# A change to a kernel

A Trainium2 kernel in raw Bass. Each change is traced through the code before it is run; then its result is given, and at the end why.

## The inputs

From the reference program:

~~~python
kernel_name = 'mk_macaron_d1_jaxref_r8_90f061'
~~~

The reference program's inputs, by name, type and shape:

~~~text
L0_attn_x: float32 [8, 1024, 128]
L0_attn_W_in: float32 [128, 772]
L0_attn_conv_w: float32 [512, 4]
L0_attn_conv_b: float32 [512]
L0_attn_dt_bias: float32 [4]
L0_attn_A_log: float32 [4]
L0_attn_D: float32 [4]
L0_attn_norm_w: float32 [256]
L0_attn_W_out: float32 [256, 128]
L0_ffn_router_w: float32 [8, 128]
L0_ffn_w_gate: float32 [8, 128, 256]
L0_ffn_w_up: float32 [8, 128, 256]
L0_ffn_w_down: float32 [8, 256, 128]
~~~

## The kernel

This version passes the check below. Parts that the changes do not touch are left out, as marked.

~~~python
import concourse.bass as bass
from concourse import mybir
from contextlib import ExitStack
P = 128
D = 128
BATCH, SEQ = 8, 1024
N = BATCH * SEQ
TILES = N // P
E = 8
H = 256
WROW = 4 * H + 2 * D
DOWN = 4 * H
LN_EPS = 1e-5
INNER = 2 * D
HEADS, HD = 4, 64
STATE = 128
# ... lines 17 to 20 left out
CT = SEQ // P
FLOOR = -110.0
# ... lines 23 to 31 left out
AX = mybir.AxisListType
# ... lines 33 to 53 left out
class Chain:
    def __init__(self, eng, sem, base=0):
        self.eng, self.sem, self.base, self.n = eng, sem, base, 0
    def __call__(self, ins):
        ins.then_inc(self.sem, 1)
        self.n += 1
        self.eng.wait_ge(self.sem, self.base + self.n)
def bc(ap, shape):
    return ap.broadcast_to(shape)
def need(eng, sem, count):
    if count > 0:
        eng.wait_ge(sem, count)
def build(nc, io, out):
    ctx = ExitStack()
    with ctx:
        def sb(name, shape, dt=fp32):
            return ctx.enter_context(nc.sbuf_tensor(name, shape, dt))
        def sem(name):
            return ctx.enter_context(nc.semaphore(name))
# ... lines 73 to 78 left out
        x_sb = sb("x_sb", [P, TILES, D])
        xn_sb = sb("xn_sb", [P, TILES, D])
        ident = sb("ident", [P, P])
# ... lines 82 to 88 stand in the diff
        thresh = sb("thresh", [P, MOST])
        tile_no = sb("tile_no", [P, 2 * (MOST + SPARE)])
        zeros = sb("zeros", [P, 4 * D])
        rw_sb = sb("rw_sb", [D, E])
        wc = [sb("wc_high", [D, CONV_K, CONV], f32r), sb("wc_low", [D, CONV_K, CONV], f32r)]
        wz = [sb("wz_high", [D, ZW], f32r), sb("wz_low", [D, ZW], f32r)]
        conv_b = sb("conv_b", [P, CH])
        w_out = sb("w_out", [P, 2, D])
# ... lines 97 to 102 stand in the diff
        w_dram = nc.dram_tensor("w_split", (E * P, WROW), fp32, kind="Internal").ap()
        xd_dram = [nc.dram_tensor(f"x_dispatched{h}", ((2 * (n + SPARE) - 1) * P, D), fp32, kind="Internal").ap()
                   for h, n in enumerate(X_HOMES)]
# ... lines 106 to 110 left out
        def guess(c, r, v):
            c(nc.vector.tensor_scalar(r.bitcast(i32), v.bitcast(i32), -0.5, float(0x5F3759DF), ALU.mult, ALU.add))
        def refine(c, r, v, tmp, times):
            for _ in range(times):
                c(nc.vector.tensor_tensor(tmp, r, r, ALU.mult))
                c(nc.vector.scalar_tensor_tensor(out=tmp, in0=tmp, scalar=-0.5, in1=v, op0=ALU.mult, op1=ALU.mult))
                c(nc.vector.scalar_tensor_tensor(out=r, in0=tmp, scalar=1.5, in1=r, op0=ALU.add, op1=ALU.mult))
        class Norms:
# ... lines 119 to 123 left out
            def __init__(self):
                self.st = sb("ln_stats", [P, CT, 6])
                self.mv = sb("ln_moments", [P, CT, 2])
                self.var = sb("ln_var", [P, CT])
                self.tmp = sb("ln_newton", [P, CT])
                self.rstd = sb("ln_rstd", [P, CT])
                self.shift = sb("ln_shift", [P, CT])
                self.more = sb("ln_rstd_and_one", [P, CT])
# ... lines 132 to 159 left out
            def plus(self, act, b, h, more=None, shift=None):
                more = self.more[:] if more is None else more
# ... lines 162 to 168 left out
        class Turned:
# ... lines 170 to 183 left out
            def high(self, act, b, h, ps):
                act.wait_ge(self.s_tr, 2 * b + h + 1)
                nc.scalar.activation(self.xT[0][:, 4 + 512 * h:516 + 512 * h], ps, ACT.Copy).then_inc(self.s_xh, 1)
            def low(self, dve, b, h, ps):
                dve.wait_ge(self.s_xh, 2 * b + h + 1)
                cols = slice(4 + 512 * h, 516 + 512 * h)
                nc.vector.tensor_tensor(self.xT[1][:, cols], ps, self.xT[0][:, cols].bitcast(fp32),
                                        ALU.subtract).then_inc(self.s_xl, 1)
        turned = Turned()
        class MixerWeights:
            STEPS = CONV_K + 2
            def __init__(self, tb):
                self.w_in = tb("w_in", [D, ZW + CONV])
                self.cw = tb("conv_w_rows", [D, CONV_K, CONV])
                self.scaled = tb("w_scaled", [D, CONV])
# ... lines 199 to 210 left out
            def load_a(self, act):
                act.dma_start(neg_a[:], io["A_log"].partition_broadcast(P)).then_inc(self.s_a_in, 16)
            def start(self, dve):
                self.c = Chain(dve, self.s_chain)
                dve.wait_ge(self.s_in, 16 * 7)
            def split(self, high, low, of):
                self.c(nc.vector.tensor_copy(high, of))
                self.c(nc.vector.tensor_tensor(low, of, high.bitcast(fp32), ALU.subtract))
            def dve(self, dve, step):
                c = self.c
                if step < CONV_K:
                    c(nc.vector.tensor_tensor(self.scaled[:], self.w_in[:, INNER:INNER + CONV], self.cw[:, step, :], ALU.mult))
                    self.split(wc[0][:, step, :], wc[1][:, step, :], self.scaled[:])
                elif step == CONV_K:
                    for to, of in ((slice(0, INNER), slice(0, INNER)), (slice(INNER, ZW), slice(INNER + CONV, ZW + CONV))):
                        self.split(wz[0][:, to], wz[1][:, to], self.w_in[:, of])
# ... lines 227 to 232 stand in the diff
            def exp_a(self, act):
                act.wait_ge(self.s_al, 1)
                nc.scalar.activation(neg_a[:], neg_a[:], ACT.Exp).then_inc(self.s_a, 1)
            def negate_a(self, dve, c):
                dve.wait_ge(self.s_a, 1)
                c(nc.vector.tensor_scalar(neg_a[:], neg_a[:], -1.0, None, ALU.mult))
        class Setup:
# ... lines 240 to 259 left out
            def fill(self, eng, part):
                home, first, end = self.FILLS[part]
                eng.wait_ge(self.s_zero, 1)
                at = first * P
                for n, r in (((end - first) // 4 * 4, 4), ((end - first) % 4, (end - first) % 4)):
                    if n:
                        to = xd_dram[home][at:at + n * P, :].rearrange("(j p r) d -> p j (r d)", p=P, r=r)
                        eng.dma_start(to, bc(zeros[:, 0:r * D].unsqueeze(1), list(to.shape))).then_inc(self.s_fill[part], 16)
                        at += n * P
            def wait_filled(self, eng, part):
                _, first, end = self.FILLS[part]
                eng.wait_ge(self.s_fill[part], 16 * (((end - first) // 4 > 0) + ((end - first) % 4 > 0)))
            def high(self, act, e):
                act.wait_ge(self.s_raw[e // 2], 96)
                w = w_res[:, e, :]
                nc.scalar.activation(w[:, 0:2 * H], w[:, 2 * H:4 * H].bitcast(fp32), ACT.Copy).then_inc(self.s_high, 1)
            def low(self, dve, e):
                dve.wait_ge(self.s_high, e + 1)
                w = w_res[:, e, :]
                nc.vector.tensor_tensor(w[:, 2 * H:4 * H], w[:, 2 * H:4 * H].bitcast(fp32), w[:, 0:2 * H].bitcast(fp32),
                                        ALU.subtract).then_inc(self.s_split, 1)
# ... lines 281 to 283 left out
            def pool(self, pool):
                c = Chain(pool, sem("constants_chain"))
                nc.gpsimd.memset(zeros[:], 0.0).then_inc(self.s_zero, 1)
                nc.gpsimd.memset(ones[:], 1.0)
                nc.gpsimd.memset(ones_bf[:], 1.0)
                nc.gpsimd.memset(ident[:], 0.0)
                c(nc.gpsimd.memset(earlier8[:], 1.0))
                up = dict(pattern=[[1, P]], base=0, channel_multiplier=-1, fill=0.0)
                down = dict(pattern=[[-1, P]], base=0, channel_multiplier=1)
# ... lines 293 to 299 stand in the diff
                                          (tile_no, [[1, 2 * (MOST + SPARE)]], 0)):
                    last = nc.gpsimd.iota(to[:], pattern=pattern, base=base, channel_multiplier=0,
                                          allow_small_or_imprecise_dtypes=True)
                c(last)
                pool.sem_inc(self.s_const, 1)
        gate = sb("gate", [P, 2, TILES])
        gsum = sb("gate_sum", [P, TILES])
        row = [sb("row1", [P, TILES], i32), sb("row2", [P, TILES], i32)]
        expert_of = sb("expert_of", [P, 2 * max(PAIRS1, PAIRS2)], i32)
        cleared = sb("cleared", [P, 1])
# ... lines 310 to 318 left out
        class Combine:
# ... lines 320 to 322 left out
            def __init__(self, tb, layer, groups):
                self.shift = TILES * layer
# ... lines 325 to 340 left out
            def dve(self, dve, t):
# ... lines 342 to 344 left out
                nc.vector.scalar_tensor_tensor(out=x_sb[:, t, :], in0=y[0][:], scalar=gate[:, 0, t:t + 1],
                                               in1=x_sb[:, t, :], op0=ALU.mult, op1=ALU.add).then_inc(self.s_one, 1)
                dve.wait_ge(self.s_one, n + 1)
                nc.vector.scalar_tensor_tensor(out=x_sb[:, t, :], in0=y[1][:], scalar=gate[:, 1, t:t + 1],
                                               in1=x_sb[:, t, :], op0=ALU.mult, op1=ALU.add).then_inc(self.s_both, 1)
        class Router:
# ... lines 351 to 417 left out
            def norm(self, act, k, part, first):
                act.wait_ge(self.s_ms, part + 1)
# ... lines 420 to 432 left out
            def xT_copy(self, act, k, ps):
                need(act, self.s_lg, k - 3)
                act.wait_ge(self.s_tr, k + 1)
                nc.scalar.activation(self.xT[k % 4][:], ps, ACT.Copy).then_inc(self.s_xT, 1)
# ... lines 437 to 531 left out
            def exponential(self, act, groups):
                tiles = slice(groups[0].first, groups[-1].end)
                act.wait_ge(self.s_selb, groups[-1].index + 1)
                nc.scalar.activation(gate[:, :, tiles], self.best[:, :, tiles], ACT.Exp, scale=-1.0).then_inc(self.s_gt, 1)
# ... lines 536 to 568 left out
        class Experts:
            def __init__(self, tag, tb, groups, router, two_banks, first_rows=None):
# ... lines 571 to 587 left out
                self.s_sg = sem(f"{tag}_silu")
# ... lines 589 to 638 left out
            def gate_up(self, pe, i):
# ... lines 640 to 642 left out
                for u in range(self.live(i)):
                    w = self.weights(i, u)
                    to = b_gu[i % 2][:, u * 512:(u + 1) * 512]
                    high, low = self.xh[i % 3][:, u * P:(u + 1) * P], self.xl[i % 3][:, u * P:(u + 1) * P]
# ... lines 647 to 658 left out
            def down(self, pe, i):
# ... lines 660 to 669 left out
            def silu(self, act, i):
# ... lines 671 to 673 left out
                nc.scalar.activation(self.sg[i % 2][:, 0:n, :], b_gu[i % 2][:].rearrange("p (u f) -> p u f", u=2)[:, 0:n, 0:H],
                                     ACT.Silu).then_inc(self.s_sg, 1)
# ... lines 676 to 681 left out
            def x_high(self, act, i):
# ... lines 683 to 685 left out
                nc.scalar.activation(self.xh[i % 3][:, 0:n], b_x[:, 0:n], ACT.Copy).then_inc(self.s_xh, 1)
            def hidden(self, dve, i):
                dve.wait_ge(self.s_sg, i + 1)
# ... lines 689 to 744 left out
        class LastRows:
# ... lines 746 to 751 left out
            def factors(self, dve, ch, r):
                rows, route = slice(CT, 2 * CT), slice(0, CT)
                dve.wait_ge(self.s_q2, CT * BATCH)
                ch(nc.vector.tensor_scalar(r.var[:, rows], self.ssq[:], 1.0 / INNER, LN_EPS, ALU.mult, ALU.add))
                ch(nc.vector.tensor_scalar(r.newton[:, rows], self.ssq2[:], 1.0 / D, None, ALU.mult))
                for j in range(CT):
                    nc.vector.bn_aggr(r.mv[:, j, :], r.st[:, j, :])
                ch(nc.vector.scalar_tensor_tensor(out=r.var[:, rows], in0=r.var[:, rows], scalar=LN_EPS, in1=r.newton[:, rows],
                                                  op0=ALU.mult, op1=ALU.add))
                ch(nc.vector.tensor_scalar(r.var[:, route], r.mv[:, route, 1], LN_EPS, None, ALU.add))
                rsqrt(ch, r.rstd[:, 0:2 * CT], r.var[:, 0:2 * CT], r.newton[:, 0:2 * CT])
                r.shifts(dve, route)
            def finish(self, dve, r):
                dve.wait_ge(norms.s_plus, 2 * BATCH)
                for c in range(CT):
                    t = TILES - CT + c
                    last = nc.vector.scalar_tensor_tensor(out=x_sb[:, t, :], in0=self.ob[:, c, :], scalar=r.rstd[:, CT + c:CT + c + 1],
                                                          in1=x_sb[:, t, :], op0=ALU.mult, op1=ALU.add)
                last.then_inc(self.s_x2, 1)
                dve.wait_ge(self.s_x2, BATCH)
        def mixer(tmp, r, s_w2, setup, first_rows, kept, stored, gates1):
            def tb(name, shape, dt=fp32):
                return tmp.enter_context(nc.sbuf_tensor(name, shape, dt))
            fetched_later = [g for g in LAYER1 if g.first >= SOON]
            combine = Combine(tb, 0, LAYER1)
            xTb = turned.xT
            side = [shared[:, s * SIDE:(s + 1) * SIDE].bitcast(fp32) for s in range(2)]
# ... lines 779 to 793 stand in the diff
            xsd = [tb(f"x_skip{i}", [P, HEADS, HD]) for i in range(2)]
            state = tb("state", [STATE, HEADS, HD])
            y = [tb(f"y{i}", [P, HEADS, HD]) for i in range(2)]
            junk = tb("squares", [P, INNER])
            junk2 = tb("squares2", [P, D])
            yT = tb("yT", [P, INNER])
# ... lines 800 to 808 left out
            stmp = tb("state_decayed", [STATE, HEADS, HD])
            b_acc, b_z, b_seg, b_g, b_tok, b_y, b_up = banks[0:2], banks[2], banks[3], banks[4], banks[5], banks[6], banks[7]
# ... lines 811 to 815 left out
            s_si = sem("m_silu")
            s_sz = sem("m_silu_z")
# ... lines 818 to 829 stand in the diff
            s_x1 = sem("m_x_dt")
            s_xw = sem("m_x_end")
# ... lines 832 to 841 left out
            B = BATCH
# ... lines 843 to 852 left out
            FREE = TILES - 2 * CT + 5
            def turned_y(t):
                return b_up[:, INNER:] if t < FREE else b_acc[t % 2][:, 0:INNER]
# ... lines 856 to 864 left out
            with nc.Block(no_gpsimd_drain=True) as block:
                @block.gpsimd
                def _(pool):
                    def skip(t):
                        pool.wait_ge(s_tc, t + 1)
                        if t >= 2:
# ... lines 871 to 884 stand in the diff
                            r.scatter(pool, GROUP_OF[n // CT], n)
                @block.sync
                def _(sp):
                    setup.fill(sp, 4)
                    setup.fill(sp, 5)
                    def weights(e):
                        sp.dma_start(w_res[:, e, :].bitcast(fp32), w_dram[e * P:(e + 1) * P, :]).then_inc(s_w2, 16)
                    sp.wait_ge(s_mid, TILES - CT)
                    sp.wait_ge(s_y, TILES - CT)
# ... lines 894 to 896 left out
                    for e, read in ((4, s_tk), (5, s_tk), (6, s_g), (7, s_mid)):
                        sp.wait_ge(read, TILES)
                        weights(e)
                @block.tensor
                def _(pe):
# ... lines 902 to 934 left out
                            pe.wait_ge(s_q2, used[1])
                    g_read = [None]
# ... lines 937 to 942 stand in the diff
                        cs = cT[b % 2]
# ... lines 944 to 964 stand in the diff
                                g_bank_free(pe)
                                r.counts(pe, g, b_g[:, 0:g.tiles * E], b_g[:, 384:384 + E])
                                g_read[0] = (r.s_cread, g.index + 1)
                    def mid(t):
                        b, c = divmod(t, CT)
# ... lines 970 to 975 left out
                        if c:
                            pe.matmul(b_y[:, INNER:], cT[b % 2][3][:, c * P:(c + 1) * P],
                                      state[:].rearrange("p h d -> p (h d)"), start=True, stop=True)
                        pe.wait_ge(s_mm, t + 1)
                        for h in range(HEADS):
                            pe.matmul(b_y[:, h * HD:(h + 1) * HD], mm[i][:, h, :], xdt[i][:, h, :], start=True, stop=True)
                        pe.wait_ge(s_xw, t + 1)
                        pe.matmul(b_up[:, 0:INNER], tok[i][:, INNER:INNER + STATE], xw[i][:].rearrange("p h d -> p (h d)"),
                                  start=True, stop=True).then_inc(s_mid, 1)
                    def turn_y(t):
# ... lines 986 to 988 left out
                        else:
                            pe.wait_ge(s_ce, 8 * B)
                            pe.wait_ge(s_yc, t - 1)
                        for k in range(2):
                            last = pe.transpose(turned_y(t)[:, k * P:(k + 1) * P],
                                                y[t % 2][:].rearrange("p h d -> p (h d)")[:, k * P:(k + 1) * P], ident[:])
# ... lines 995 to 1004 left out
                    for g in range(8):
                        conv(0, g)
# ... lines 1007 to 1013 stand in the diff
                        b, c = divmod(t, CT)
                        more = b + 1 < B
                        if t + 1 < TILES:
                            front(t + 1)
                        if c == 5 and b + 2 < B:
                            turn(b + 2)
                        convs = [(b + ahead, g) for ahead, g in CONVS[c] if b + ahead < B and (ahead, g) != EARLY]
# ... lines 1021 to 1027 left out
                        if more and c < ZSTEPS:
# ... lines 1029 to 1036 left out
                        if more and c < ZSTEPS:
# ... lines 1038 to 1046 left out
                        for q in range(ROUTED):
                            h = since(t, q, TURN)
                            if h in (0, 1):
# ... lines 1050 to 1052 left out
                                g_read[0] = (r.s_xT, KS * q + 2 * h + 2)
                    turn_y(TILES - 1)
                    project(TILES - 1)
                @block.scalar
                def _(act):
                    def x_high(b):
                        for h in range(2):
                            act.wait_ge(s_z, CT * b)
                            act.wait_ge(s_cv, 8 * b)
                            turned.high(act, b, h, b_acc[h][:])
# ... lines 1063 to 1070 left out
                    def z_copy(b, c):
                        act.wait_ge(s_z, CT * b + c + 1)
                        nc.scalar.activation(zr[b % 2][:, c, :], b_z[:, 0:ZW], ACT.Copy).then_inc(s_zc, 1)
                    def silus(b):
# ... lines 1075 to 1078 left out
                            last = nc.scalar.activation(cT[b % 2][k][:], cT[b % 2][k][:], ACT.Silu)
                        last.then_inc(s_si, 1)
                        nc.scalar.activation(zr[b % 2][:, :, 0:INNER], zr[b % 2][:, :, 0:INNER], ACT.Silu).then_inc(s_sz, 1)
# ... lines 1082 to 1095 stand in the diff
                        act.wait_ge(s_tk, t + 1)
                        if t >= 2:
                            act.wait_ge(s_mid, t - 1)
                            act.wait_ge(s_xd, t - 1)
                        n = INNER + STATE
                        nc.scalar.activation(tok[i][:, 0:n], b_tok[:, 0:n], ACT.Copy).then_inc(s_tc, 1)
                        if c == 0:
                            if b >= 2:
# ... lines 1104 to 1109 stand in the diff
                        act.wait_ge(s_yt, t + 1)
                        if t >= 1:
                            act.wait_ge(s_o, t)
                        nc.scalar.activation(yT[:], turned_y(t), ACT.Copy).then_inc(s_yc, 1)
# ... lines 1114 to 1119 left out
                    def out_copy(t):
                        b, c = divmod(t, CT)
                        act.wait_ge(s_o, t + 1)
                        nc.scalar.activation(ob[b % 2][:, c, :], b_z[:, 0:D], ACT.Copy)
# ... lines 1124 to 1133 left out
                        if g in (4, 5):
                            act.wait_ge(norms.s_factors, 2)
                            norms.act(act, 1, g - 4)
# ... lines 1137 to 1144 stand in the diff
                    for h in range(2):
                        norms.plus(act, 1, h)
                    conv_copy(1, 2)
                    for t in range(TILES):
                        b, c = divmod(t, CT)
# ... lines 1150 to 1161 stand in the diff
                            z_copy(b + 1, 2 * c)
                        for ahead, g in CONVS[c]:
                            if b + ahead < B:
                                conv_copy(b + ahead, g)
                        if more and c == 5:
# ... lines 1167 to 1169 left out
                        if more and c < ZSTEPS:
                            z_copy(b + 1, 2 * c + 1)
                        for q in range(ROUTED):
                            h = since(t, q, TURN)
                            if h in (0, 1):
                                act.wait_ge(r.s_tr, KS * q + 2 * h + 2)
                                for n in range(2):
                                    r.xT_copy(act, KS * q + 2 * h + n, b_g[:, n * 2 * P:(n + 1) * 2 * P])
                            half = since(t, q, NORM)
                            if half in (0, 1):
# ... lines 1180 to 1187 stand in the diff
                        if b + 2 < B and c in (6, 7):
                            norms.plus(act, b + 2, c - 6, rstd_one[:], shift2[:, 0:CT])
                    y_copy(TILES - 1)
                    out_copy(TILES - 1)
                @block.vector
                def _(dve):
                    ch = Chain(dve, norms.s_chain, norms.chained)
                    rc = Chain(dve, r.s_ch)
                    def residual(t):
# ... lines 1197 to 1199 left out
                        norms.stats(ch, t)
                    def x_low(b):
                        for h in range(2):
                            turned.low(dve, b, h, b_acc[h][:])
                    def dt_raw(b):
# ... lines 1205 to 1207 left out
                        ch(nc.vector.tensor_tensor(d[:], z[:, :, INNER:], bc(dt_bias[:].unsqueeze(1), [P, CT, HEADS]), ALU.add))
                        ch(nc.vector.tensor_scalar(e3[:], d[:], -1.0, None, ALU.mult))
                        nc.vector.tensor_tensor(e1[:], d[:], e3[:], ALU.max).then_inc(s_d0, 1)
                    def dt_end(b):
                        d = dt[b % 2]
                        dve.wait_ge(s_d1, b + 1)
                        ch(nc.vector.tensor_scalar(e3[:], e2[:], 2.0, None, ALU.add))
                        ch(nc.vector.reciprocal(e3[:], e3[:]))
                        ch(nc.vector.tensor_tensor(e2[:], e2[:], e3[:], ALU.mult))
                        ch(nc.vector.tensor_tensor(e1[:], e2[:], e2[:], ALU.mult))
                        ch(nc.vector.tensor_scalar(e3[:], e1[:], 2.0 / 15, None, ALU.mult))
                        for n in (13, 11, 9, 7, 5, 3):
# ... lines 1220 to 1235 stand in the diff
                        hd = [P, HEADS, HD]
# ... lines 1237 to 1244 stand in the diff
                    def after_mid(t):
                        b, c = divmod(t, CT)
                        i = t % 2
                        hd = [P, HEADS, HD]
                        up = b_up[:, 0:INNER].rearrange("p (h d) -> p h d", d=HD)
                        yd, yo = (b_y[:, n * INNER:(n + 1) * INNER].rearrange("p (h d) -> p h d", d=HD) for n in range(2))
                        if c:
                            ch(nc.vector.tensor_tensor(stmp[:], state[:], bc(exs[b % 2][:, 1, c, :].unsqueeze(2), hd), ALU.mult))
                        dve.wait_ge(s_mid, t + 1)
                        if c:
                            nc.vector.tensor_tensor(state[:], stmp[:], up, ALU.add).then_inc(s_st, 1)
# ... lines 1256 to 1261 left out
                        if c:
                            ch(nc.vector.tensor_tensor(y[i][:], yo, bc(exs[b % 2][:, 0, c, :].unsqueeze(2), hd), ALU.mult))
                            ch(nc.vector.tensor_tensor(y[i][:], y[i][:], xsd[i][:], ALU.add))
                            nc.vector.tensor_tensor(y[i][:], y[i][:], yd, ALU.add).then_inc(s_yd, 1)
                        else:
                            nc.vector.tensor_tensor(y[i][:], xsd[i][:], yd, ALU.add).then_inc(s_yd, 1)
                        dve.wait_ge(s_yd, t + 1)
                        dve.wait_ge(s_sz, b + 1)
                        nc.vector.tensor_tensor(y[i][:], y[i][:], zr[b % 2][:, c, 0:INNER].rearrange("p (h d) -> p h d", d=HD),
# ... lines 1271 to 1290 left out
                    def factors(b):
                        low, high = (0 if b else CT), (2 * CT if b < 2 else 3 * CT)
# ... lines 1293 to 1299 left out
                        if b < B:
                            nc.vector.scalar_tensor_tensor(out=shift2[:, 0:high - CT], in0=mv2[:, 0:high - CT, 0], scalar=-1.0,
                                                           in1=rstd3[:, CT:high], op0=ALU.mult, op1=ALU.mult).then_inc(s_fac, 1)
# ... lines 1303 to 1320 left out
                    for t in range(TILES):
# ... lines 1322 to 1326 left out
                        if b + 2 < B and c == 5:
# ... lines 1328 to 1332 left out
                        for q in range(ROUTED):
# ... lines 1334 to 1338 left out
                            if since(t, q, COUNTS) == 0:
                                r.needs(dve, rc, g, b_g[:, 384:384 + E])
                                r.bases(dve, rc, g, b_g[:, 0:g.tiles * E])
# ... lines 1342 to 1347 left out
                        if t + AHEAD < TILES:
# ... lines 1349 to 1351 left out
                        for q in range(ROUTED):
                            if q in LAST_OF and since(t, q, CHOOSE) == 0:
                                r.choose(dve, rc, LAST_OF[q], 1)
# ... lines 1355 to 1361 stand in the diff
                                if since(t, q, STATS[n]) == 0:
                                    at = CT * q + 4 * n
                                    r.stats(dve, rc, range(at, at + 4), CT * q)
                    r.chained = rc.n
                    norms.chained += ch.n
# ... lines 1367 to 1378 left out
        class Placing:
            def __init__(self, r, g, part_first, taken, chosen, stages):
                self.r, self.g, self.part_first, self.taken, self.chosen = r, g, part_first, taken, chosen
                self.stages = stages
                self.bases_read = chosen + stages[BASES]
                self.rows_known = chosen + stages[ROWS2]
                self.known = chosen + stages[TABLE]
            def pe(self, pe, i):
                if i == self.chosen + self.stages[COUNT]:
# ... lines 1388 to 1440 left out
        def first_stage(tmp, mixer_weights, setup):
            def tb(name, shape, dt=fp32):
                return tmp.enter_context(nc.sbuf_tensor(f"f1_{name}", shape, dt))
# ... lines 1444 to 1469 left out
            with nc.Block(no_gpsimd_drain=True) as block:
                @block.sync
                def _(sp):
                    setup.load_x(sp, 0)
                    sp.dma_start(rw_sb[:], io["router_wT"]).then_inc(setup.s_rw, 16)
# ... lines 1475 to 1491 left out
                    sp.wait_ge(setup.s_wst, 16 * E)
                @block.gpsimd
                def _(pool):
                    setup.pool(pool)
                    for g in LAYER1:
                        setup.wait_filled(pool, g.index)
# ... lines 1498 to 1508 left out
                def _(pe):
                    pe.wait_ge(setup.s_const, 1)
                    pe.wait_ge(setup.s_rw, 16)
# ... lines 1512 to 1526 left out
                    for i in range(-3, PAIRS1 + 2):
                        if i == 0:
                            pe.wait_ge(setup.s_split, E)
# ... lines 1530 to 1573 left out
                def _(dve):
                    c = Chain(dve, r.s_ch)
                    ln_chain = Chain(dve, norms.s_chain)
                    def stats(g, at=0):
                        for b in range(g.first // CT, (g.end + CT - 1) // CT):
                            dve.wait_ge(setup.s_x[b], 16)
# ... lines 1580 to 1598 left out
                    dve.wait_ge(setup.s_const, 1)
# ... lines 1600 to 1611 left out
                    for i in range(-3, PAIRS1 + 2):
# ... lines 1613 to 1615 left out
                        if i in STATS:
                            at = late.first + 4 * (i - STATS[0])
                            dve.wait_ge(setup.s_x[at // CT], 16)
# ... lines 1619 to 1652 left out
        def last_stage(tmp, r, s_w2, setup, first_rows, last_rows):
# ... lines 1654 to 1678 left out
            with nc.Block(no_gpsimd_drain=True) as block:
                @block.sync
                def _(sp):
# ... lines 1682 to 1696 left out
                    sp.wait_ge(s_out, 16 * TILES // 2)
                @block.gpsimd
                def _(pool):
                    for part in (4, 5):
                        setup.wait_filled(pool, part)
# ... lines 1702 to 1750 left out
        setup = Setup()
# ... lines 1752 to 1785 left out
~~~

## The check

Each version is built for the chip and then run in the instruction-level simulator with its race detector on. The run must end, and the outputs must be finite and agree with the reference within bounds. A version can fail by a data race, a semaphore race, a deadlock, NaN or inf, wrong values, a read of memory that it has not written, or a refusal by the build. The simulator fills memory that was never written with NaN and refuses most reads of bytes that still belong to an earlier tile. The race detector takes semaphore waits and drains, with what follows from them, as order. Queue order serves between TensorE's matmuls and transposes, except in the row-tile case below; on another engine it does not order a compute instruction's write after an earlier compute instruction's read, whatever the distance. It also counts as data races, when nothing orders them, two engines on one PSUM bank and 32-partition quadrant, reads included; two matmuls from different row tiles of one tiling mode into one bank and quadrant; and two Pool instructions in which different Q7 cores both read or both write the same 16 partitions, the cores being counted from each operand's start partition. A wait on an engine's compute instruction covers its earlier compute instructions. Most reads of SBUF or PSUM bytes last written under another tensor's name are refused, padding included.

## Change 1, to the kernel above

~~~diff
--- before.py
+++ after.py
@@ -82,7 +82,7 @@
         before_bf = sb("before_bf", [P, P], bf16)
         ones_bf = sb("ones_bf", [P, P], bf16)
         upto = sb("upto", [P, P])
-        after = sb("after", [P, P])
+        not_after = sb("not_after", [P, P], bf16)
         ones = sb("ones", [P, P])
         rank8 = sb("rank8", [P, E])
         earlier8 = sb("earlier8", [P, E, E])
@@ -97,6 +97,9 @@
         dt_bias = sb("dt_bias", [P, HEADS])
         neg_a = sb("neg_a", [P, HEADS])
         d_skip = sb("d_skip", [P, HEADS])
+        part = sb("part", [P, 2])
+        head_of = sb("head_of", [P, HEADS])
+        chunk_of = sb("chunk_of", [P, CT])
         SIDE = CH * SEQ + CT * ZW
         shared = sb("shared", [P, 2 * SIDE], f32r)
         w_res = shared[:, 0:E * WROW].rearrange("p (e f) -> p e f", e=E)
@@ -227,6 +230,19 @@
                 else:
                     for k in range(2):
                         c(nc.vector.tensor_scalar(w_out[:, k, :], w_out[:, k, :], self.norm_w[:, k:k + 1], None, ALU.mult))
+                    self.parts()
+            def parts(self):
+                c = self.c
+                c(nc.vector.tensor_scalar(not_after[:], ident[:], -32768.0, None, ALU.mult))
+                low, same = self.scaled[:, 0:32], self.scaled[:, 32:64]
+                c(nc.vector.tensor_tensor(low, ident[:, 32:64], ident[:, 96:128], ALU.add))
+                c(nc.vector.tensor_tensor(same, ident[:, 0:32], ident[:, 64:96], ALU.add))
+                c(nc.vector.tensor_reduce(part[:, 0:1], same, AX.X, ALU.add))
+                c(nc.vector.tensor_reduce(part[:, 1:2], low, AX.X, ALU.add))
+                c(nc.vector.tensor_tensor(part[:, 0:1], part[:, 0:1], part[:, 1:2], ALU.subtract))
+                c(nc.vector.tensor_tensor(same, same, low, ALU.add))
+                c(nc.vector.tensor_reduce(head_of[:], same.rearrange("p (c h) -> p h c", h=HEADS), AX.X, ALU.add))
+                c(nc.vector.tensor_reduce(chunk_of[:], same.rearrange("p (c h) -> p c h", h=HEADS), AX.X, ALU.add))
             def clamp_a(self, dve):
                 dve.wait_ge(self.s_a_in, 16)
                 nc.vector.tensor_scalar(neg_a[:], neg_a[:], 88.0, None, ALU.min).then_inc(self.s_al, 1)
@@ -293,7 +309,6 @@
                 nc.gpsimd.affine_select(out=ident[:], in_=ident[:], compare_op=ALU.not_equal, fill=1.0, **down)
                 nc.gpsimd.affine_select(out=before_bf[:], in_=ones_bf[:], compare_op=ALU.is_gt, **up)
                 nc.gpsimd.affine_select(out=upto[:], in_=ones[:], compare_op=ALU.is_ge, **up)
-                nc.gpsimd.affine_select(out=after[:], in_=ones[:], compare_op=ALU.is_gt, fill=0.0, **down)
                 nc.gpsimd.affine_select(out=earlier8[:], in_=earlier8[:], compare_op=ALU.is_gt,
                                         pattern=[[1, E], [-1, E]], base=0, channel_multiplier=0, fill=0.0)
                 for to, pattern, base in ((rank8, [[-1, E]], E), (thresh, [[P, MOST]], 0),
@@ -779,15 +794,16 @@
             cT = [[side[s][:, k * SEQ:(k + 1) * SEQ] for k in range(CH)] for s in range(2)]
             zr = [side[s][:, CH * SEQ:].rearrange("p (c w) -> p c w", w=ZW) for s in range(2)]
             dt = [tb(f"dt{s}", [P, CT, HEADS]) for s in range(2)]
-            da = [tb(f"da{s}", [P, CT, HEADS]) for s in range(2)]
+            da = tb("da", [P, 4, CT, HEADS])
+            sums_high, sums = zeros[:, 0:P].bitcast(f32r), zeros[:, P:2 * P]
+            chosen = tb("sums_chosen", [P, CT, P], f32r)
+            by_head = tb("sums_by_head", [P, HEADS, P], f32r)
             e1 = tb("softplus_e", [P, CT, HEADS])
             e2 = tb("softplus_s", [P, CT, HEADS])
             e3 = tb("softplus_q", [P, CT, HEADS])
             tok = [tb(f"tok{i}", [P, INNER + STATE]) for i in range(2)]
             exs = [tb(f"chunk_decay{i}", [P, 2, CT, HEADS]) for i in range(2)]
-            dam = [tb(f"da_masked{i}", [P, HEADS, P]) for i in range(2)]
             seg = [tb(f"decay{i}", [P, HEADS, P]) for i in range(2)]
-            gm = tb("g_masked", [P, P])
             mm = [tb(f"mix{i}", [P, HEADS, P]) for i in range(2)]
             xdt = [tb(f"x_dt{i}", [P, HEADS, HD]) for i in range(2)]
             xw = [tb(f"x_end{i}", [P, HEADS, HD]) for i in range(2)]
@@ -818,12 +834,14 @@
             s_d0 = sem("m_dt_raw")
             s_d1 = sem("m_dt_exp")
             s_da = sem("m_da")
-            s_dm = sem("m_da_masked")
+            s_cum = sem("m_sums")
+            s_hc = sem("m_sums_copied")
+            s_rl = sem("m_sums_laid_out")
+            s_lay = sem("m_sums_chain")
             s_xd = sem("m_x_skip")
             s_tk = sem("m_tokens_turned")
             s_tc = sem("m_tokens_copied")
             s_g = sem("m_g")
-            s_gm = sem("m_g_masked")
             s_sg = sem("m_segments")
             s_eg = sem("m_decays")
             s_mm = sem("m_mix")
@@ -871,14 +889,35 @@
                             pool.wait_ge(s_y, t - 1)
                         nc.gpsimd.tensor_tensor(xsd[t % 2][:], tok[t % 2][:, 0:INNER].rearrange("p (h d) -> p h d", d=HD),
                                                 bc(d_skip[:].unsqueeze(2), [P, HEADS, HD]), ALU.mult).then_inc(s_xd, 1)
+                    laid = Chain(pool, s_lay)
+                    def constants():
+                        top, low = slice(0, P // 2), slice(P // 2, P)
+                        nc.gpsimd.tensor_copy(chosen[top], bc(chunk_of[top].unsqueeze(2), [P // 2, CT, P]))
+                        laid(nc.gpsimd.tensor_copy(by_head[low], bc(head_of[low].unsqueeze(2), [P // 2, HEADS, P])))
+                        laid(nc.gpsimd.tensor_scalar(chunk_of[low], chunk_of[low], -1.0, None, ALU.mult))
+                    def lay_out(b):
+                        top, low = slice(0, P // 2), slice(P // 2, P)
+                        pool.wait_ge(s_hc, b + 1)
+                        high = zeros[:, 0:P]
+                        laid(nc.gpsimd.tensor_scalar(high, high, part[:, 0:1], None, ALU.mult))
+                        laid(nc.gpsimd.tensor_tensor(sums[:], sums[:], high, ALU.add))
+                        pool.wait_ge(s_sg, CT * b)
+                        nc.gpsimd.tensor_tensor(chosen[low], bc(sums[low].unsqueeze(1), [P // 2, CT, P]),
+                                                bc(chunk_of[low].unsqueeze(2), [P // 2, CT, P]), ALU.mult)
+                        nc.gpsimd.tensor_tensor(by_head[top], bc(sums[top].unsqueeze(1), [P // 2, HEADS, P]),
+                                                bc(head_of[top].unsqueeze(2), [P // 2, HEADS, P]), ALU.mult).then_inc(s_rl, 1)
                     stored.wait_stored(pool, PAIRS1)
                     for t in range(SOON, AHEAD + 2):
                         pool.wait_ge(s_ce, t - SOON + 1)
                         combine.pool(pool, t)
+                    constants()
+                    lay_out(0)
                     skip(0)
                     for t in range(TILES):
                         if t + 1 < TILES:
                             skip(t + 1)
+                        if t % CT == 6 and t // CT + 1 < B:
+                            lay_out(t // CT + 1)
                         if t + AHEAD + 2 < TILES:
                             combine.pool(pool, t + AHEAD + 2)
                         for n in sends(t):
@@ -937,6 +976,10 @@
                     def g_bank_free(pe):
                         if g_read[0]:
                             pe.wait_ge(*g_read[0])
+                    def running_sums(b):
+                        pe.wait_ge(s_da, b + 1)
+                        pe.matmul(b_tok[:, INNER + STATE:], da[:].rearrange("p k c h -> p (k c h)"), upto[:], start=True, stop=True
+                                  ).then_inc(s_cum, 1)
                     def front(t):
                         b, c = divmod(t, CT)
                         cols = slice(c * P, (c + 1) * P)
@@ -944,21 +987,23 @@
                         pe.wait_ge(s_si, b + 1)
                         if t >= 1:
                             pe.wait_ge(s_eg, t)
-                        pe.wait_ge(s_da, b + 1)
                         for j, k in enumerate((0, 1, 2)):
                             last = pe.transpose(b_tok[:, j * P:(j + 1) * P], cs[k][:, cols], ident[:])
                         if c == 0:
-                            every = da[b % 2][:].rearrange("p c h -> p (c h)")
+                            every = da[:, 0].rearrange("p c h -> p (c h)")
                             at, n = INNER + STATE, CT * HEADS
                             pe.matmul(b_tok[:, at:at + n], upto[:], every, start=True, stop=True)
                             last = pe.matmul(b_tok[:, at + n:at + 2 * n], ones[:], every, start=True, stop=True)
                         last.then_inc(s_tk, 1)
+                        if c == CT - 1 and b + 1 < B:
+                            running_sums(b + 1)
                         g_bank_free(pe)
                         pe.matmul(b_g[:, 0:P], cs[2][:, cols], cs[3][:, cols], start=True, stop=True).then_inc(s_g, 1)
-                        g_read[0] = (s_gm, t + 1)
-                        pe.wait_ge(s_dm, t + 1)
-                        pe.matmul(b_seg[:], after[:], dam[t % 2][:].rearrange("p h i -> p (h i)"), start=True,
-                                  stop=True).then_inc(s_sg, 1)
+                        g_read[0] = (s_mm, t + 1)
+                        pe.wait_ge(s_rl, b + 1)
+                        pe.matmul(b_seg[:], chosen[:, c, :], by_head[:].rearrange("p h i -> p (h i)"), start=True, stop=False)
+                        pe.matmul(b_seg[:].rearrange("p (h i) -> p h i", h=HEADS), before_bf[:],
+                                  bc(not_after[:].unsqueeze(1), [P, HEADS, P]), start=False, stop=True).then_inc(s_sg, 1)
                     def count(t):
                         for q, g in LAST_OF.items():
                             if q < ROUTED and since(t, q, COUNTS) == 0:
@@ -1007,7 +1052,9 @@
                         zdt(0, g)
                     turn(1)
                     conv(1, 0)
+                    running_sums(0)
                     conv(1, 1)
+                    pe.wait_ge(s_hc, 1)
                     front(0)
                     conv(1, 2)
                     for t in range(TILES):
@@ -1082,14 +1129,11 @@
                     def dt_exp(b):
                         act.wait_ge(s_d0, b + 1)
                         nc.scalar.activation(e2[:], e1[:], ACT.Exp, scale=-1.0).then_inc(s_d1, 1)
-                    def mask(t):
-                        b, c = divmod(t, CT)
-                        act.wait_ge(s_da, b + 1)
-                        if t >= 2:
-                            act.wait_ge(s_sg, t - 1)
-                        for h in range(HEADS):
-                            last = nc.scalar.activation(dam[t % 2][:, h, :], upto[:], ACT.Copy, scale=da[b % 2][:, c, h:h + 1])
-                        last.then_inc(s_dm, 1)
+                    def copy_sums(b):
+                        act.wait_ge(s_cum, b + 1)
+                        need(act, s_rl, b)
+                        nc.scalar.activation(sums_high[:], b_tok[:, INNER + STATE:], ACT.Copy)
+                        nc.scalar.activation(sums[:], b_tok[:, INNER + STATE:], ACT.Copy, scale=part[:, 1:2]).then_inc(s_hc, 1)
                     def front(t):
                         i = t % 2
                         b, c = divmod(t, CT)
@@ -1104,6 +1148,8 @@
                                 act.wait_ge(s_y, CT * (b - 1))
                             nc.scalar.activation(exs[b % 2][:].rearrange("p k c h -> p (k c h)"),
                                                  b_tok[:, n:n + 2 * CT * HEADS], ACT.Exp)
+                        if c == CT - 1 and b + 1 < B:
+                            copy_sums(b + 1)
                         act.wait_ge(s_sg, t + 1)
                         nc.scalar.activation(seg[i][:].rearrange("p h i -> p (h i)"), b_seg[:], ACT.Exp).then_inc(s_eg, 1)
                     def y_copy(t):
@@ -1137,8 +1183,9 @@
                     x_high(1)
                     dt_exp(0)
                     silus(0)
-                    mask(0)
-                    mask(1)
+                    for fill in (4, 5):
+                        setup.wait_filled(act, fill)
+                    copy_sums(0)
                     conv_copy(1, 0)
                     conv_copy(1, 1)
                     front(0)
@@ -1150,12 +1197,12 @@
                         more = b + 1 < B
                         if t + 1 < TILES:
                             front(t + 1)
+                        if more and c == 4:
+                            dt_exp(b + 1)
                         if c == 5:
                             y_copy(t - 1)
                             if b + 2 < B:
                                 x_high(b + 2)
-                        if t + 2 < TILES:
-                            mask(t + 2)
                         if t >= 1 and c != 5:
                             y_copy(t - 1)
                         if more and c < ZSTEPS:
@@ -1180,8 +1227,6 @@
                                 act.wait_ge(s_fac, q + 3)
                                 for n in (2 * half, 2 * half + 1):
                                     r.normed(act, KS * q + n, CT * q, rstd3[:, 2 * CT:], shift2[:, CT:])
-                        if more and c == 4:
-                            dt_exp(b + 1)
                         if b + 2 < B and c in (3, 4):
                             act.wait_ge(s_fac, b + 1)
                             norms.act(act, b + 2, c - 3, rstd3[:, CT:2 * CT], shift2[:, 0:CT])
@@ -1220,16 +1265,14 @@
                             ch(nc.vector.scalar_tensor_tensor(out=e3[:], in0=e3[:], scalar=2.0 / n, in1=e1[:], op0=ALU.add, op1=ALU.mult))
                         ch(nc.vector.scalar_tensor_tensor(out=e3[:], in0=e3[:], scalar=2.0, in1=e2[:], op0=ALU.add, op1=ALU.mult))
                         ch(nc.vector.scalar_tensor_tensor(out=d[:], in0=d[:], scalar=0.0, in1=e3[:], op0=ALU.max, op1=ALU.add))
-                        ch(nc.vector.tensor_tensor(da[b % 2][:], d[:], bc(neg_a[:].unsqueeze(1), [P, CT, HEADS]), ALU.mult))
-                        nc.vector.tensor_scalar(da[b % 2][:], da[b % 2][:], FLOOR, None, ALU.max).then_inc(s_da, 1)
+                        ch(nc.vector.tensor_tensor(e3[:], d[:], bc(neg_a[:].unsqueeze(1), [P, CT, HEADS]), ALU.mult))
+                        nc.vector.tensor_scalar(da[:].rearrange("p k c h -> p k (c h)"),
+                                                bc(e3[:].rearrange("p c h -> p (c h)").unsqueeze(1), [P, 4, CT * HEADS]), FLOOR, None,
+                                                ALU.max).then_inc(s_da, 1)
                         dve.wait_ge(s_da, b + 1)
                     def mix(t):
                         b, c = divmod(t, CT)
                         i = t % 2
-                        dve.wait_ge(s_g, t + 1)
-                        if t >= 1:
-                            dve.wait_ge(s_mm, t)
-                        nc.vector.tensor_tensor(gm[:], b_g[:, 0:P], upto[:], ALU.mult).then_inc(s_gm, 1)
                         dve.wait_ge(s_tc, t + 1)
                         if t >= 2:
                             dve.wait_ge(s_mid, t - 1)
@@ -1237,8 +1280,8 @@
                         nc.vector.tensor_tensor(xdt[i][:], tok[i][:, 0:INNER].rearrange("p (h d) -> p h d", d=HD),
                                                 bc(dt[b % 2][:, c, :].unsqueeze(2), hd), ALU.mult).then_inc(s_x1, 1)
                         dve.wait_ge(s_eg, t + 1)
-                        dve.wait_ge(s_gm, t + 1)
-                        nc.vector.tensor_tensor(mm[i][:], seg[i][:], bc(gm[:].unsqueeze(1), [P, HEADS, P]), ALU.mult
+                        dve.wait_ge(s_g, t + 1)
+                        nc.vector.tensor_tensor(mm[i][:], seg[i][:], bc(b_g[:, 0:P].unsqueeze(1), [P, HEADS, P]), ALU.mult
                                                 ).then_inc(s_mm, 1)
                         dve.wait_ge(s_x1, t + 1)
                         nc.vector.tensor_tensor(xw[i][:], xdt[i][:], bc(seg[i][:, :, P - 1:P], hd), ALU.mult).then_inc(s_xw, 1)
@@ -1355,7 +1398,7 @@
                                 r.select(dve, rc, LAST_OF[q])
                             if since(t, q, LOGITS) == 0:
                                 r.take(dve, CT * q, CT, GROUP_OF[q].first, b_g[:, 0:CT * E], q)
-                        if b + 1 < B and c == 5:
+                        if b + 1 < B and c == 4:
                             dt_end(b + 1)
                         for q in range(ROUTED):
                             for n in range(2):
~~~

### Trace

1. The diff, in order.
 - `after` [P,P] goes and `not_after` bf16 comes.
 - `part` [P,2], `head_of` [P,HEADS] and `chunk_of` [P,CT] are added.
 - `parts()` runs on the vector engine at the last weight step and fills them.
 - The Pool select for `after` goes.
 - `da` becomes one [P,4,CT,HEADS] buffer. `sums_high` and `sums` are views of `zeros`. `chosen` and `by_head` are new f32r buffers. `dam` and `gm` go.
 - Semaphores `s_cum`, `s_hc`, `s_rl`, `s_lay` replace `s_dm` and `s_gm`.
 - Pool gets `constants` and `lay_out`.
 - TensorE gets `running_sums` into `b_tok` (banks[5]) and two accumulating matmuls into `b_seg`.
 - ScalarE gets `copy_sums` for `mask`, waits for fills 4 and 5, and an earlier `dt_exp`.
 - VectorE drops the `gm` multiply, writes `da` four times over, reads `b_g` directly in `mix`, and calls `dt_end` at c == 4.

2. Sizes. CT = 1024/128 = 8 and HEADS = 4. Per partition, `chosen` adds 4096 bytes, `by_head` 2048 and `da` 512. The two `dam` (4096), `gm` (512) and two old `da` (256) leave. In bytes, `after` to `not_after` saves 256, and the three small buffers take 8 + 16 + 32. Net growth is about 1.5 KiB, and the total cannot be formed from the printed lines.

3. `parts()` by hand. `ident[:, 32:64] + ident[:, 96:128]` is one at partitions 32–63 and 96–127, in column p mod 32. `same` covers 0–31 and 64–95. `part[:, 1:2]` becomes 1 for the copies k = 1, 3, and `part[:, 0:1]` becomes +1 for k = 0, 2 and -1 for k = 1, 3. After the add, `same` [P,32] is one-hot in p mod 32 = 4c + h. Each step goes through the chain, so each vector read follows its write's completion. `ident` comes from Pool under `s_const`, which the vector stream waits for with `dve.wait_ge(setup.s_const, 1)`.

4. The two indicators. `head_of[:]` takes `same.rearrange("p (c h) -> p h c", h=HEADS)`, shape [128,4,8]. Reduced over X, the 8 chunks, it gives [128,4], and `head_of` is [128,4]. This fits.

5. The next line is `c(nc.vector.tensor_reduce(chunk_of[:], same.rearrange("p (c h) -> p h c", h=HEADS), AX.X, ALU.add))`. The input is again [128,4,8], the reduction again removes the 8, and the result has 4 elements per partition. `chunk_of` is `sb("chunk_of", [P, CT])`, 8 elements. Could another reading make the counts agree? `AX.X` is the innermost axis, as the preceding line needs for `head_of`, so no. The operand promises 8 and the operation yields 4. The Trainium skill's page on DVE operands and state says that writes must match the dst access pattern exactly, and that fewer elements than promised hang the engine. The instruction is malformed in shape before any data is considered.

6. What would the values be if it were accepted? The sums are per head, so the chunk index could not come out. `chosen[:, c, :]` for c = 4..7 would rest on elements nothing filled. Acceptance does not rescue the version.

7. `running_sums`. `da` flattened gives M = 4·8·4 = 128, and `upto` has N = 128. The output is `b_tok[:, 384:512]`, inside one 2 KiB bank. Partition 32k + 4c + h receives the running sum of (c,h). At the start, `running_sums(0)` is followed by `pe.wait_ge(s_hc, 1)` before `front(0)`, so ScalarE's reads of that bank are finished. Closed for block 0.

8. The same routine inside `front(t)` at c == 7, t = 7, b = 0. TensorE transposes into `b_tok[:, 0:384]`, raises `s_tk` to 8, then runs `running_sums(1)`. Its only wait is `pe.wait_ge(s_da, 2)`. ScalarE's `front(7)` waits for `s_tk` 8 and copies `b_tok[:, 0:384]`, raising `s_tc` to 8. Does anything put the matmul after that copy? `s_da` = 2 comes from `dt_end(1)` at t = 4, which does not depend on the copy of t = 7. TensorE has no wait on `s_tc` there. So ScalarE reads and TensorE writes bank 5 in all quadrants with no order. The Trainium skill's PSUM page counts disjoint columns of one bank and quadrant as a collision. A data race, repeated at t = 15, 23 and on to 55.

9. Single `da`. `dt_end(1)` overwrites it at t = 4. The readers `running_sums(0)` and the `every` matmuls of `front(0)` precede the `s_g` and `s_eg` increments that `mix(0)` waited for. This reuse closes.

10. `zeros` as scratch. Fills 4 and 5 are issued by the sync engine, and ScalarE waits for both before `copy_sums(0)`. Earlier fills are awaited by Pool in the first stage for the LAYER1 groups. Any later uses of `zeros` would be in lines left out. `copy_sums(1)` has `need(act, s_rl, 1)`, so Pool's reads and rewrites of block 0 are complete.

11. `lay_out(1)` at t = 6. It rewrites `chosen[low]` and `by_head[top]` after `pool.wait_ge(s_sg, 8)`, which is `front(7)`'s matmuls. `front(8)` waits for `s_rl` 2. `s_hc` 2 comes from `copy_sums(1)` in `front(7)`, whose `skip(7)` was issued earlier, so no cycle shows. The two halves use Pool cores counted from the start partition, and chained waits stand between dependent whole and half accesses.

12. Mask arithmetic. `before_bf[k,m]` is 1 for m > k and `not_after` is -32768 on the diagonal, so entries with i < j get -32768 and Exp gives 0. The first matmul starts the group and the second continues it over the same 512 columns. Sound.

13. Direct `b_g` read. `g_read` is `(s_mm, t + 1)`, and `mix` waits for `s_g` t + 1. The bank is released after the only reader.

14. Weighing. Two faults stand: the `chunk_of` reduction with 4 results for an 8-element output, present in the instruction as it is built, and the unordered bank 5 access at t = 7. The shape fault is met when the instruction is created, before anything is simulated. Whether the builder checks this shape is not shown. Were it let through, the race would be a leading alternative. The forecast is a refusal at the build.

Verdict before the run: the build refuses it (chance of passing: 3 in 100).

### Result

The version failed with a data race.

~~~text
RaceCondition: Serialization hazard (Pool instruction with Q7 core 4 reading SBUF partitions 64-79 then Pool instruction with Q7 core 0 reading SBUF partitions 64-79): the earlier instruction completes at semaphore $111 >= 192 and engine Pool has only waited for $111 >= 160 when the current instruction issues; two Q7 cores both reading, or both writing, the same 16 SBUF partitions at the same time can corrupt data and hang the Pool engine (seen on trn2 hardware). Make the Pool engine wait for the earlier instruction's completion before it issues the current one.
Earlier instruction:
I-10306 :  PL DMACopy out=[dt.float32@y_in21_set:[[128, 128], [1, 128]]] in=[dt.float32@y_dispatched2_set:[[128, 6016], [1, 128]], dt.int32@row2_set+22:[[64, 128], [1, 1]], R[Pool_last_index_10304]] queue=qPoolDynamic mode=Copy oob_is_err=True cce_op=AluOpType.bypass single_packet=False ant_dge_precooked=False  update:S[rows_back2]+=16
Current instruction:
I-10317 :  PL TensorCopy out=[dt.float32r@sums_by_head_set+32768:[[512, 64], [1, 512]]] in=[dt.float32@head_of_set+256:[[4, 64], [1, 4], [0, 128]]]  update:S[m_sums_chain]++1
~~~

## Trying a fix

The earlier gather reads its offsets in `row2` from partition 0, so core 4 reads partitions 64-79. It completes at `rows_back2` 192; Pool has waited for 160. `constants` then copies `head_of[low]`, an operand starting at partition 64, so core 0 reads them. Step 11 took chained waits as enough; those cover neither gathers nor the `skip` that follows. The same slip stands in the `chunk_of[low]` negation and `chosen[low]`. The repair must give each partition its usual core: full-height operations with per-partition factors need no wait on gathers still in flight, and the gathers' waits are not printed. The race of step 8 is also mended: `running_sums` is put after ScalarE's copy out of bank 5, so TensorE waits for `s_tc`.

~~~diff
--- before.py
+++ after.py
@@ -98,5 +98,5 @@
         neg_a = sb("neg_a", [P, HEADS])
         d_skip = sb("d_skip", [P, HEADS])
-        part = sb("part", [P, 2])
+        part = sb("part", [P, 5])
         head_of = sb("head_of", [P, HEADS])
         chunk_of = sb("chunk_of", [P, CT])
@@ -242,4 +242,7 @@
                 c(nc.vector.tensor_tensor(part[:, 0:1], part[:, 0:1], part[:, 1:2], ALU.subtract))
                 c(nc.vector.tensor_tensor(same, same, low, ALU.add))
+                c(nc.vector.tensor_reduce(part[:, 2:3], ident[:, 0:P // 2], AX.X, ALU.add))
+                c(nc.vector.tensor_reduce(part[:, 3:4], ident[:, P // 2:P], AX.X, ALU.add))
+                c(nc.vector.tensor_scalar(part[:, 4:5], part[:, 3:4], -1.0, None, ALU.mult))
                 c(nc.vector.tensor_reduce(head_of[:], same.rearrange("p (c h) -> p h c", h=HEADS), AX.X, ALU.add))
                 c(nc.vector.tensor_reduce(chunk_of[:], same.rearrange("p (c h) -> p c h", h=HEADS), AX.X, ALU.add))
@@ -891,25 +894,20 @@
                                                 bc(d_skip[:].unsqueeze(2), [P, HEADS, HD]), ALU.mult).then_inc(s_xd, 1)
                     laid = Chain(pool, s_lay)
-                    def constants():
-                        top, low = slice(0, P // 2), slice(P // 2, P)
-                        nc.gpsimd.tensor_copy(chosen[top], bc(chunk_of[top].unsqueeze(2), [P // 2, CT, P]))
-                        laid(nc.gpsimd.tensor_copy(by_head[low], bc(head_of[low].unsqueeze(2), [P // 2, HEADS, P])))
-                        laid(nc.gpsimd.tensor_scalar(chunk_of[low], chunk_of[low], -1.0, None, ALU.mult))
                     def lay_out(b):
-                        top, low = slice(0, P // 2), slice(P // 2, P)
                         pool.wait_ge(s_hc, b + 1)
                         high = zeros[:, 0:P]
                         laid(nc.gpsimd.tensor_scalar(high, high, part[:, 0:1], None, ALU.mult))
                         laid(nc.gpsimd.tensor_tensor(sums[:], sums[:], high, ALU.add))
+                        laid(nc.gpsimd.tensor_scalar(high, sums[:], part[:, 4:5], part[:, 2:3], ALU.mult, ALU.add))
+                        laid(nc.gpsimd.tensor_scalar(sums[:], sums[:], part[:, 2:3], part[:, 3:4], ALU.mult, ALU.add))
                         pool.wait_ge(s_sg, CT * b)
-                        nc.gpsimd.tensor_tensor(chosen[low], bc(sums[low].unsqueeze(1), [P // 2, CT, P]),
-                                                bc(chunk_of[low].unsqueeze(2), [P // 2, CT, P]), ALU.mult)
-                        nc.gpsimd.tensor_tensor(by_head[top], bc(sums[top].unsqueeze(1), [P // 2, HEADS, P]),
-                                                bc(head_of[top].unsqueeze(2), [P // 2, HEADS, P]), ALU.mult).then_inc(s_rl, 1)
+                        nc.gpsimd.tensor_tensor(chosen[:], bc(high.unsqueeze(1), [P, CT, P]),
+                                                bc(chunk_of[:].unsqueeze(2), [P, CT, P]), ALU.mult)
+                        nc.gpsimd.tensor_tensor(by_head[:], bc(sums[:].unsqueeze(1), [P, HEADS, P]),
+                                                bc(head_of[:].unsqueeze(2), [P, HEADS, P]), ALU.mult).then_inc(s_rl, 1)
                     stored.wait_stored(pool, PAIRS1)
                     for t in range(SOON, AHEAD + 2):
                         pool.wait_ge(s_ce, t - SOON + 1)
                         combine.pool(pool, t)
-                    constants()
                     lay_out(0)
                     skip(0)
@@ -997,4 +995,5 @@
                         last.then_inc(s_tk, 1)
                         if c == CT - 1 and b + 1 < B:
+                            pe.wait_ge(s_tc, t + 1)
                             running_sums(b + 1)
                         g_bank_free(pe)
~~~

Every operand of `lay_out` now starts at partition 0, so the reported hazard cannot arise there. The factors give `chosen` one above and the negated sums below, and `by_head` the sums above and one below. The wait on `s_tc` is met by a ScalarE copy that needs nothing later from TensorE. `part` grows by 12 bytes. Remaining risks are the two pointer scalars on Pool, the moved `dt_exp` and `dt_end`, and uses of `zeros` in lines left out. Chance of passing: 66 in 100.

The patched version passed the check.

The run confirms that the version with full-height `lay_out` and the `s_tc` wait passes; it was not run on a chip. The patch cures the reported hazard, since the half-height operands are gone. It gives up constant halves written once: both are rewritten for each block, and TensorE now waits for ScalarE's token copy before `running_sums` of blocks 1 to 7. That wait was not tested alone. The try's "must" is too strong: a wait for the earlier Pool instruction's completion, which the message asks for, would also order the pair it names.

## Why change 1 failed

By the check's rule, two Pool instructions need a completion wait or an explicit drain between them when different Q7 cores both read, or both write, the same 16 partitions. Cores are counted from each operand's start, and sharing no bytes does not help. Before the change, the printed Pool computes, such as `skip`, spanned all partitions, so each core kept its own. On a chip, the message says, the overlap can corrupt data and hang the engine.

The trace in hindsight. Step 11 missed it: it tested only dependent accesses and never visited `constants()` or its Pool neighbours. A printed pair showed the class. In `lay_out(0)`, `chosen[low]` reads 64–79 on core 0. Then `skip(0)` reads all of `tok`, core 4 on 64–79, after a wait on `s_tc` that nothing ties to `s_rl` (not run).

Step 14, resting on step 5, forecast a refusal, but the build went through. Step 5 misquotes the line: the diff has `"p (c h) -> p c h"` for `chunk_of`, which leaves 8 results for 8 elements. Step 6 falls with it. The patched version keeps that line and passes.

Step 8's bank 5 race follows from the code but was not the one reported. The patched version closes it with `pe.wait_ge(s_tc, t + 1)`.

To carry over. When a change adds Pool instructions, moves the start partition of their operands or removes a wait between them, compare each with the Pool instructions around it, gathers and pure reads included, and look for a completion wait or an explicit drain between any two in which different Q7 cores both read, or both write, the same 16 partitions.
